# A change to a kernel

A Trainium2 kernel in raw Bass. Each change is traced through the code before it is run; then its result is given, and at the end why.

## The inputs

From the reference program:

~~~python
kernel_name = 'mk_decoder_postln_d1_seqx_r4_18d0d2'
~~~

The reference program's inputs, by name, type and shape:

~~~text
x: float32 [8, 512, 512]
ctx_2048: float32 [8, 64, 512]
mask_BxS2_bk0: bool [8, 64]
L0_attn_wqkv: float32 [1536, 512]
L0_attn_wg: float32 [512, 512]
L0_attn_wo: float32 [512, 512]
L0_attn_gn_weight: float32 [8]
L0_attn_gn_bias: float32 [8]
L0_ffn_w_up_q: int32 [2048, 512]
L0_ffn_w_up_scale: float32 [2048, 8]
L0_ffn_b_up: float32 [2048]
L0_ffn_w_up_lora_a: float32 [512, 16]
L0_ffn_w_up_lora_b: float32 [16, 2048]
L0_ffn_w_down_q: int32 [512, 2048]
L0_ffn_w_down_scale: float32 [512, 32]
L0_ffn_b_down: float32 [512]
L0_ffn_w_down_lora_a: float32 [2048, 16]
L0_ffn_w_down_lora_b: float32 [16, 512]
~~~

## The kernel

This version passes the check below. Parts that the changes do not touch are left out, as marked.

~~~python
import numpy as np
import concourse.bass as bass
from concourse import mybir
from contextlib import ExitStack
F32 = mybir.dt.float32
F32R = mybir.dt.float32r
I32 = mybir.dt.int32
U8 = mybir.dt.uint8
ALU = mybir.AluOpType
ACT = mybir.ActivationFunctionType
AX = mybir.AxisListType
B, S, D = 8, 512, 512
P = 128
NH, HD, ROT = 8, 64, 32
NC = S // P
NK = D // P
NP = NH // 2
M = 64
FF = 2048
NF = FF // P
QB = 64
R = 16
EPS = 1e-5
NEG = 1e30
# ... lines 25 to 32 stand in the diff
def pass_order(ret, proj):
    return PASS_BOTH if ret and proj else PASS_PROJ if proj else PASS_RET
def then_order(ret, proj):
    return THEN_BOTH if ret and proj else THEN_PROJ if proj else THEN_RET
def pass_base(b):
    return 0 if isinstance(b, int) and b < 0 else b * len(PASS_BOTH) + len(PASS_PROJ)
def tables():
    f = np.float32
    inv = (f(1.0) / (f(10000.0) ** (np.arange(0, ROT, 2, dtype=f) / f(ROT)))).astype(f)
    t = np.arange(S, dtype=f)
    ang = (t[:, None] * inv[None, :]).astype(f)
    ang = np.repeat(ang, 2, axis=-1).astype(np.float64)
    base = ((np.arange(0, ROT, 2, dtype=f) + f(0.4 * ROT)) / f(1.4 * ROT)).astype(np.float64)
# ... lines 46 to 50 left out
    for n, s_ in enumerate((sc, 1.0 / sc)):
        rot[:, 0, n] = np.cos(ang) * s_
        rot[:, 1, n] = np.sin(ang) * s_ * sign
    gamma = 1.0 - 2.0 ** (-5.0 - np.arange(NH))
    dist = np.arange(S) - S // 2
    dec = np.stack([gamma[None] ** dist[:, None], gamma[None] ** -dist[:, None]], axis=1)
    tab = np.concatenate([rot.reshape(S, -1), dec.reshape(S, -1)], axis=1)
    tab = tab.reshape(NC, P, -1).transpose(1, 0, 2)
    j, i = np.arange(P)[:, None], np.arange(P)[None, :]
    causal = (j <= i).astype(f)
    heads = np.where((j // HD) == (i // HD), 1.0 / HD, 0.0).astype(f)
    return np.ascontiguousarray(tab.astype(f)), np.concatenate([causal, heads, np.eye(P, dtype=f)], axis=1)
def stacked(a, rows, total):
    out = np.zeros((total, a.shape[1]), a.dtype)
# ... lines 65 to 75 stand in the diff
    eng.wait_ge(sem, value)
class Links:
    def __init__(self, eng, sem, base):
        self.eng, self.sem, self.base, self.n = eng, sem, base, 0
    def __call__(self, ins):
        ins.then_inc(self.sem, 1)
# ... lines 82 to 110 stand in the diff
        self.at[who] += count
        assert self.at[who] <= self.pieces
        return range(first, first + count)
    def load_small(self, eng):
        for dst, src in zip(self.raw, self.source):
            rows, cols = src.shape
            eng.dma_start(dst[0:rows, 0:cols], src).then_inc(self.small_in, 16)
    def load(self, eng):
        slots = len(self.q)
# ... lines 120 to 175 stand in the diff
        def pb(name, shape):
            return stack.enter_context(nc.psum_tensor(name, shape, F32))
        def sem(name):
            return stack.enter_context(nc.semaphore(name))
        wqk_h, wqk_l = w1_h[:, :, 0:2 * D], w1_l[:, :, 0:2 * D]
        wvg_h, wvg_l = w1_h[:, :, 2 * D:4 * D], w1_l[:, :, 2 * D:4 * D]
        wo_h, wo_l = sb("wo_h", [P, NK, D], F32R), sb("wo_l", [P, NK, D], F32R)
        x_raw = sb("x_raw", [P, NK, S])
        x_h, x_l = sb("x_h", [P, NK, S], F32R), sb("x_l", [P, NK, S], F32R)
        x_tok = sb("x_tok", [P, NC, D])
        qk_tok = sb("qk_tok", [P, NC, 2, NH, HD])
        v_tok = sb("v_tok", [P, NC, D])
        q_T, k_T = sb("q_T", [P, NP, S]), sb("k_T", [P, NP, S])
        sc_T = sb("sc_T", [P, 4, NC, P])
        state = sb("state", [P, NC - 1, NP, P])
# ... lines 191 to 197 stand in the diff
        gn_s = sb("gn_s", [P, 2, NP])
        half = sb("half", [P, NC])
        pad = sb("pad", [P, 1])
        bn6 = sb("bn6", [P, NC, 6])
        mv = sb("mv", [P, 2])
# ... lines 203 to 207 left out
        acc = pb("acc", [P, 2, 512])
# ... lines 209 to 211 left out
        wx_in = [sem(f"wx_in{k}") for k in range(NK)]
        wv_in, wg_in, wo_in = sem("wv_in"), sem("wg_in"), sem("wo_in")
        const_in, x_in, xtok_in, x1_out = sem("const_in"), sem("x_in"), sem("xtok_in"), sem("x1_out")
        first_hi, first_lo = sem("first_hi"), sem("first_lo")
        w_hi, w_lo = sem("w_hi"), sem("w_lo")
        xs_hi, xs_lo = sem("xs_hi"), sem("xs_lo")
        init = sem("init")
        qk_done, v_done, g_done, t_done, s_done = map(sem, ("qk_done", "v_done", "g_done", "t_done", "s_done"))
        sc_done, r_done, st_done, o_done = map(sem, ("sc_done", "r_done", "st_done", "o_done"))
        qk_read, rot_done, pas_read, t_read, s_read, sc_read = map(
            sem, ("qk_read", "rot_done", "pas_read", "t_read", "s_read", "sc_read"))
        sq_done, gate_done = sem("sq_done"), sem("gate_done")
        bn_done, ve_done, rs_done, ab_done, aff_done, y_done = map(
            sem, ("bn_done", "ve_done", "rs_done", "ab_done", "aff_done", "y_done"))
        o_read, lnve_done, lnrs_done, x1_done = map(sem, ("o_read", "lnve_done", "lnrs_done", "x1_done"))
# ... lines 227 to 239 stand in the diff
                part(b, True, True, True)
            part(B - 2, True, True, False)
            part(B - 1, True, False, False)
        block = stack.enter_context(nc.Block())
        @block.sync
        def _(sp):
            for k in range(NK):
                rows = slice(k * P, (k + 1) * P)
                sp.dma_start(qk_tok[:, k, :, :, :].rearrange("p a h d -> p (a h d)"), wqkT[rows, :]).then_inc(wx_in[k], 16)
                sp.dma_start(x_raw[:, k, :], xT[0, rows, :]).then_inc(wx_in[k], 16)
            sp.dma_start(tab_s[:, :, :], tab).then_inc(const_in, 16)
            sp.dma_start(cst[:, :], consts).then_inc(const_in, 16)
            for e in range(2):
                for n, g in enumerate((gnw, gnb)):
                    src = g[e:e + 1, :].to_broadcast([HD, NP])
                    sp.dma_start(gn_s[e * HD:(e + 1) * HD, n, :], src).then_inc(const_in, 16)
            sp.dma_start(v_tok[:, :, :], wvgT.rearrange("(k p) n -> p k n", p=P)[:, :, 0:D]).then_inc(wv_in, 16)
            sp.dma_start(gate[:, :, :], wvgT.rearrange("(k p) n -> p k n", p=P)[:, :, D:2 * D]).then_inc(wg_in, 16)
            sp.dma_start(sc_T[:, :, :, :].rearrange("p a c q -> p a (c q)"),
                         woT.rearrange("(k p) n -> p k n", p=P)).then_inc(wo_in, 16)
            def part(b, ret, proj, more):
                if more:
                    if ret:
                        sp.wait_ge(xs_hi, b + 1)
                        sp.wait_ge(xs_lo, b + 1)
                    else:
                        sp.wait_ge(first_hi, NK)
# ... lines 267 to 276 stand in the diff
                    sp.dma_start(x1s[b].rearrange("(c p) n -> p c n", p=P), x_tok[:, :, :]).then_inc(x1_out, 16)
                    sp.wait_ge(x1_out, 16 * (b + 1))
                if proj:
                    sp.dma_start(x_tok[:, :, :], x[b + 1].rearrange("(c p) n -> p c n", p=P)).then_inc(xtok_in, 16)
            run(sp, part)
        @block.tensor
        def _(pe):
# ... lines 284 to 287 left out
            def project_qk(b, c):
                first = isinstance(b, int) and b == 0 and c == 0
                if c == 0:
                    if not (isinstance(b, int) and b == 0):
                        pe.wait_ge(xs_hi, b)
                        pe.wait_ge(xs_lo, b)
# ... lines 294 to 297 left out
                for n in range(2):
                    for k in range(NK):
# ... lines 300 to 302 left out
                        cols = slice(n * D, (n + 1) * D)
# ... lines 304 to 319 left out
            def project_gate(b, p, bank):
# ... lines 321 to 323 left out
                cols = slice(D + p * P, D + (p + 1) * P)
# ... lines 325 to 327 left out
                last.then_inc(g_done, 1)
# ... lines 329 to 341 left out
            def chunk_state(b, c, v3):
# ... lines 343 to 347 left out
                for p in range(NP):
                    cols = slice(p * P, (p + 1) * P)
# ... lines 350 to 353 left out
            def scores(b, h):
# ... lines 355 to 359 left out
                rows = slice(e * HD, (e + 1) * HD)
# ... lines 361 to 365 left out
            def retention(b, p):
# ... lines 367 to 372 left out
                for c in range(NC):
# ... lines 374 to 377 left out
                    for e in range(2):
                        rows = slice(e * HD, (e + 1) * HD)
# ... lines 380 to 400 left out
            def part(b, ret, proj, more):
                order = pass_order(ret, proj)
                def stage(what, n):
# ... lines 404 to 406 left out
                    bank = pass_bank(b, ret, proj, (what, n))
                    if what == "ST":
                        head_stats(b, n, bank)
                    elif what == "V":
# ... lines 411 to 413 left out
                for p in range(NP):
                    if ret and p:
                        scores(b, 2 * p)
                        scores(b, 2 * p + 1)
                    if proj:
# ... lines 419 to 424 stand in the diff
                        retention(b, p)
                    if not proj:
                        prep.products(pe, PIECES_AT_PAIR[p])
                for what, n in then_order(ret, proj):
                    stage(what, n)
                if not proj:
                    prep.products(pe, PIECES_AT_NORM)
                for c in range(NC):
                    if ret:
                        project_out(b, c)
                    if proj and c < NC - 1:
                        chunk_state(b + 1, c, pass_base(b) + order.index(("V", 3)) + 1)
# ... lines 437 to 443 left out
        def _(act):
            for k in range(NK):
                act.wait_ge(wx_in[k], 32)
                nc.scalar.activation(wqk_h[:, k, :], qk_tok[:, k, :, :, :].rearrange("p a h d -> p (a h d)"), ACT.Copy)
                nc.scalar.activation(x_h[:, k, :], x_raw[:, k, :], ACT.Copy).then_inc(first_hi, 1)
            act.wait_ge(wv_in, 16)
            nc.scalar.activation(wvg_h[:, :, 0:D], v_tok[:, :, :], ACT.Copy).then_inc(w_hi, 1)
            act.wait_ge(wg_in, 16)
            nc.scalar.activation(wvg_h[:, :, D:2 * D], gate[:, :, :], ACT.Copy).then_inc(w_hi, 1)
            def norm_pair(b, p):
# ... lines 454 to 456 left out
                nc.scalar.activation(y_t[:, p % 2, :], pret[p % 2][:, :], ACT.Identity, bias=ab_b[:, 0:1],
                                     scale=ab[:, 2:3]).then_inc(aff_done, 1)
            def read_stats(b, p, bank):
                act.wait_ge(st_done, NP * b + p + 1)
                nc.scalar.activation(hm[:, :], bank[:, 0:2], ACT.Copy).then_inc(pas_read, 1)
            def part(b, ret, proj, more):
                order = pass_order(ret, proj)
                def stage(what, i):
                    r = b + 1
                    if what == "T":
                        dst = (q_T, k_T)[i % 2]
                        act.wait_ge(t_done, 2 * NP * r + i + 1)
                        nc.scalar.activation(dst[:, i // 2, :], psc[i % 2][:, :, :], ACT.Copy).then_inc(t_read, 1)
# ... lines 470 to 473 left out
                    elif what == "V":
                        act.wait_ge(v_done, NC * r + i + 1)
                        nc.scalar.activation(v_tok[:, i, :], bank[:, :], ACT.Copy).then_inc(pas_read, 1)
                    else:
                        tmp = sc_T[:, i, :, :].rearrange("p c q -> p (c q)")
                        act.wait_ge(g_done, NP * r + i + 1)
                        if ret:
                            act.wait_ge(y_done, NP * b + i + 1)
                        else:
                            act.wait_ge(w_lo, 3)
                        nc.scalar.activation(tmp, bank[:, :], ACT.Tanh, scale=0.5).then_inc(act_link, 1)
                        nc.scalar.activation(gate[:, i, :], bank[:, :], ACT.Copy).then_inc(pas_read, 1)
                        act.wait_ge(act_link, 2 * NP * r + 2 * i + 1)
                        nc.scalar.activation(tmp, tmp, ACT.Square, bias=1.0, scale=-1.0).then_inc(act_link, 1)
# ... lines 488 to 502 stand in the diff
                        if c == 0:
                            act.wait_ge(wo_in, 16)
                            nc.scalar.activation(wo_h[:, :, :], sc_T[:, :, :, :].rearrange("p a c q -> p a (c q)"),
                                                 ACT.Copy).then_inc(w_hi, 1)
                for what, i in then_order(ret, proj):
                    stage(what, i)
                    if ret and (what, i) == (("V", 2) if proj else ("ST", 3)):
                        norm_pair(b, NP - 1)
                if not proj:
                    prep.hi_parts(act, PIECES_AT_NORM + sum(PIECES_AT_OUT))
                if more:
# ... lines 514 to 519 stand in the diff
            def sub(dst, a, hi):
                return nc.vector.tensor_tensor(dst, a, hi.bitcast(F32), ALU.subtract)
            nc.vector.memset(half[:, :], -0.5).then_inc(init, 1)
            nc.vector.memset(state[:, :, :, :], 0.0).then_inc(dve_link, 1)
            for k in range(NK):
                dve.wait_ge(first_hi, k + 1)
                sub(wqk_l[:, k, :], qk_tok[:, k, :, :, :].rearrange("p a h d -> p (a h d)"), wqk_h[:, k, :])
                sub(x_l[:, k, :], x_raw[:, k, :], x_h[:, k, :]).then_inc(first_lo, 1)
# ... lines 528 to 532 left out
            def weight_lo(n):
                hi, lo, raw_w = ((wvg_h[:, :, 0:D], wvg_l[:, :, 0:D], v_tok[:, :, :]),
# ... lines 535 to 537 left out
                sub(lo, raw_w, hi).then_inc(w_lo, 1)
            def mask_scores(b, h):
# ... lines 540 to 542 left out
                nc.vector.tensor_tensor(sc_T[:, h % 4, :, :], psc[h % 2][:, :, :],
                                        causal.unsqueeze(1).to_broadcast([P, NC, P]), ALU.mult).then_inc(sc_read, 1)
# ... lines 545 to 562 left out
            def pair_variance(b, p, link, st):
                dve.wait_ge(pas_read, st)
# ... lines 565 to 581 left out
            def finish_gate(b, p, link):
                tmp = sc_T[:, p, :, :].rearrange("p c q -> p (c q)")
                dve.wait_ge(sq_done, NP * b + p + 1)
                link(nc.vector.reciprocal(tmp, tmp))
                nc.vector.scalar_tensor_tensor(gate[:, p, :], tmp, -0.125, gate[:, p, :],
                                               ALU.add, ALU.mult).then_inc(gate_done, 1)
# ... lines 588 to 622 left out
            def part(b, ret, proj, more):
                first = isinstance(b, int) and b < 0
                link = Links(dve, dve_link, 1 if first else 1 + LINKS_PROJ + b * (LINKS_PROJ + LINKS_RET))
                order = pass_order(ret, proj)
                st = lambda p: pass_base(b) + order.index(("ST", p)) + 1
                for p in range(NP):
                    if ret and p:
                        mask_scores(b, 2 * p)
                        mask_scores(b, 2 * p + 1)
                        pair_variance(b, p - 1, link, st(p - 1))
                    if proj:
# ... lines 634 to 639 stand in the diff
                        pair_moments(b, p, link)
                        if p:
                            gated(b, p - 1, link)
                    if not proj:
                        prep.dequantise(dve, PIECES_AT_PAIR[p])
                if ret:
                    pair_variance(b, NP - 1, link, st(NP - 1))
                    pair_affine(b, NP - 1, link)
                    gated(b, NP - 1, link)
                if not proj:
                    prep.dequantise(dve, PIECES_AT_NORM)
                for c in range(NC):
                    if proj and c == 0:
                        for p in range(NP - 1):
                            finish_gate(b + 1, p, link)
                    if ret:
# ... lines 656 to 668 stand in the diff
            run(dve, part)
        @block.gpsimd
        def _(pool):
            pool.wait_ge(init, 1)
            pool.wait_ge(const_in, 16 * 6)
            def rotate(b, c):
                pool.wait_ge(qk_read, NC * b + c + 1)
                nc.gpsimd.tensor_tensor(rot_a[:, :, :, :], rot_a[:, :, :, :], rot_b[:, :, :, :],
                                        ALU.add).then_inc(pool_link, 1)
                pool.wait_ge(pool_link, NC * b + c + 1)
                dc = tab_s[:, c, 4 * ROT:4 * ROT + 2 * NH].rearrange("p (a h) -> p a h", a=2)\
                    .unsqueeze(3).to_broadcast([P, 2, NH, ROT])
                nc.gpsimd.tensor_tensor(qk_tok[:, c, :, :, 0:ROT], rot_a[:, :, :, :], dc, ALU.mult).then_inc(rot_done, 1)
            def rstd(b, p):
                pool.wait_ge(ve_done, NP * b + p + 1)
                nc.gpsimd.tensor_tensor(ab[:, 1:2], ab[:, 0:1], half[:, 0:1], ALU.pow).then_inc(rs_done, 1)
            def part(b, ret, proj, more):
                for p in range(NP):
                    if ret and p:
# ... lines 688 to 710 stand in the diff
        def pb(name, shape):
            return stack.enter_context(nc.psum_tensor(name, shape, F32))
        def sem(name):
            return stack.enter_context(nc.semaphore(name))
        NHID = 2
        wd_h, wd_l = sb("wd_h", [P, NF, D], F32R), sb("wd_l", [P, NF, D], F32R)
        w_new = sb("w_new", [P, 4, 512])
        bup_s, bdn_s = sb("bup_s", [P, NF]), sb("bdn_s", [P, D])
        x1 = sb("x1", [P, NC, D])
        x1_T = sb("x1_T", [P, NK, S])
        x2_h, x2_l = sb("x2_h", [P, NK, S], F32R), sb("x2_l", [P, NK, S], F32R)
        x2b = sb("x2b", [P, NC, D])
        hid = sb("hid", [P, 2, S])
        hid_h, hid_l = sb("hid_h", [P, NHID, S], F32R), sb("hid_l", [P, NHID, S], F32R)
        z_out = sb("z_out", [P, 2, D])
# ... lines 726 to 737 left out
        pdn = [pb(f"pdn{i}", [P, 512]) for i in range(NC)]
        pup = [pb(f"pup{i}", [P, 512]) for i in range(2)]
        pxa = [pb(f"pxa{i}", [P, 512]) for i in range(2)]
        x1_in, ctx_inn, z_free = sem("x1_in"), sem("ctx_inn"), [sem("z_free0"), sem("z_free1")]
        init = sem("init2")
        t1_done, sc_done, ta_done, rd_done, t2_done, up_done, dn_done = map(
            sem, ("t1_done", "xsc_done", "ta_done", "rd_done", "t2_done", "up_done", "dn_done"))
        t1_read, ctxh_done, ta_hi, exp_done, t2_hi, hid_done = map(
            sem, ("t1_read", "ctxh_done", "ta_hi", "exp_done", "t2_hi", "hid_done"))
        ctxl_done, mask_done, shift_done, prob_done, ta_lo, rd_read, lnve_done, x2_done, t2_lo, hidl_done = map(
            sem, ("ctxl_done", "mask_done", "shift_done", "prob_done", "ta_lo", "rd_read", "xlnve_done", "x2_done",
                  "t2_lo", "hidl_done"))
        pdn_free, fnve_done, z_done = sem("pdn_free"), sem("fnve_done"), sem("z_done")
# ... lines 751 to 764 stand in the diff
        def run(eng, part):
            part(-1, False, True)
            with eng.Fori(0, B - 1) as b:
                part(b, True, True)
            part(B - 1, True, False)
        @block.sync
        def _(sp):
# ... lines 772 to 790 stand in the diff
                        sp.wait_ge(z_done, NC * b + c + 1)
                        sp.dma_start(out[b, c * P:(c + 1) * P, :], z_out[:, c % 2, :]).then_inc(z_free[c % 2], 16)
            run(sp, part)
            for z in z_free:
                sp.wait_ge(z, 16 * (B * NC // 2 + 1))
        @block.tensor
        def _(pe):
# ... lines 798 to 803 left out
            def transpose_x1(b, k):
                if k == 0:
                    pe.wait_ge(x1_in, 16 * (b + 1))
                if k >= 2:
                    pe.wait_ge(t1_read, NK * b + k - 1)
# ... lines 809 to 811 left out
            def scores(b):
                pe.wait_ge(t1_read, NK * (b + 1))
# ... lines 814 to 825 left out
            def read_memory(b, c):
# ... lines 827 to 832 left out
                rows, ts = slice((c % 2) * M, (c % 2 + 1) * M), slice(c // 2 * P, (c // 2 + 1) * P)
                split3(pxa[c % 2][:, :], p_Th[rows, ts], p_Tl[rows, ts], ctx_h[rows, :], ctx_l[rows, :], True, True).then_inc(rd_done, 1)
            def transpose_x2(b, k):
                if k == 0:
                    pe.wait_ge(x2_done, b + 1)
                if k >= 2:
                    pe.wait_ge(t2_hi, NK * b + k - 1)
                    pe.wait_ge(t2_lo, NK * b + k - 1)
                for c in range(NC):
# ... lines 842 to 854 stand in the diff
            def down(b, f, chunks=range(NC)):
                pe.wait_ge(hidl_done, NF * b + f + 1)
                if f == 0 and first_row(b):
                    pe.wait_ge(prep.w_done, NF)
                    pe.wait_ge(prep.hi_done, NF)
                    pe.wait_ge(prep.lo_done, NF)
                if f == 0 and not first_row(b):
                    pe.wait_ge(pdn_free, NC * b)
                for c in chunks:
                    ts = slice(c * P, (c + 1) * P)
                    last = split3(pdn[c][:, :], hid_h[:, f % NHID, ts], hid_l[:, f % NHID, ts], wd_h[:, f, :],
                                  wd_l[:, f, :], f == 0, f == NF - 1)
                if c == NC - 1:
                    last.then_inc(dn_done, 1)
            def part(b, ffn, xattn):
# ... lines 870 to 881 left out
                for f in range(HEAD, NF):
                    if ffn:
                        up(b, f)
                    beside(f)
                    if ffn:
                        down(b, f - 1)
                    else:
                        prep.products(pe, PIECES_BESIDE.get(f, 0))
# ... lines 890 to 899 stand in the diff
                        if f:
                            down(b + 1, f - 1)
            run(pe, part)
# ... lines 903 to 909 stand in the diff
                if f >= 2 or not first_row(b):
                    act.wait_ge(hidl_done, NF * b + f - 1)
                    act.wait_ge(dn_done, NF * b + f - 1)
                nc.scalar.activation(hid[:, f % 2, :], pup[f % 2][:, :], ACT.Relu, bias=bup_s[:, f:f + 1])
                nc.scalar.activation(hid_h[:, f % NHID, :], pup[f % 2][:, :], ACT.Relu,
                                     bias=bup_s[:, f:f + 1]).then_inc(hid_done, 1)
            def part(b, ffn, xattn):
                r = b + 1
# ... lines 918 to 924 stand in the diff
                        for k in (2 * (f - 5), 2 * (f - 5) + 1):
                            act.wait_ge(t1_done, NK * r + k + 1)
                            nc.scalar.activation(x1_T[:, k, :], pxa[k % 2][:, :], ACT.Copy).then_inc(t1_read, 1)
                    if f == 8:
                        act.wait_ge(shift_done, r + 1)
                        nc.scalar.activation(sm[:, :, :], sm[:, :, :], ACT.Exp).then_inc(exp_done, 1)
                    if f == 9:
                        act.wait_ge(ta_done, r + 1)
                        nc.scalar.activation(p_Th[:, :], pxa[1][:, 0:2 * P], ACT.Copy).then_inc(ta_hi, 1)
                for f in range(HEAD, NF):
                    if ffn:
# ... lines 936 to 939 left out
                if xattn:
                    for k in range(NK):
                        act.wait_ge(t2_done, NK * r + k + 1)
                        nc.scalar.activation(x2_h[:, k, :], pxa[k % 2][:, :], ACT.Copy).then_inc(t2_hi, 1)
# ... lines 944 to 947 left out
        def _(dve):
# ... lines 949 to 978 left out
            def hid_lo(b, f):
                dve.wait_ge(hid_done, NF * b + f + 1)
                if f >= 2 or not first_row(b):
                    dve.wait_ge(dn_done, NF * b + f - 1)
                sub(hid_l[:, f % NHID, :], hid[:, f % 2, :], hid_h[:, f % NHID, :]).then_inc(hidl_done, 1)
            def part(b, ffn, xattn):
                r = b + 1
                first = isinstance(b, int) and b < 0
                link = Links(dve, dve_link, 0 if first else LINKS_X + b * (LINKS_X + LINKS_F))
# ... lines 988 to 994 stand in the diff
                    if f == 9:
                        softmax_sum(r, link)
                        dve.wait_ge(ta_hi, r + 1)
                        sub(p_Tl[:, :], pxa[1][:, 0:2 * P], p_Th[:, :]).then_inc(ta_lo, 1)
                    if 10 <= f < 14:
                        c = f - 10
                        dve.wait_ge(rd_done, NC * r + c + 1)
                        if c == 0:
                            dve.wait_ge(prob_done, 3 * (r + 1))
                        nc.vector.scalar_tensor_tensor(x1[:, c, :], pxa[c % 2][:, :], ssum[:, c:c + 1], x1[:, c, :],
# ... lines 1005 to 1029 left out
                if xattn:
                    for k in range(NK):
                        dve.wait_ge(t2_hi, NK * r + k + 1)
                        sub(x2_l[:, k, :], pxa[k % 2][:, :], x2_h[:, k, :]).then_inc(t2_lo, 1)
                if ffn:
                    dve.wait_ge(dn_done, NF * (b + 1))
                    dve.wait_ge(x2b_done, b + 1)
                    for c in range(NC):
                        nc.vector.tensor_tensor(x2b[:, c, :], pdn[c][:, :], x2b[:, c, :], ALU.add).then_inc(pdn_free, 1)
# ... lines 1039 to 1061 left out
        def _(pool):
# ... lines 1063 to 1065 left out
            def part(b, ffn, xattn):
# ... lines 1067 to 1075 left out
                if xattn:
                    pool.wait_ge(t2_done, NK * (b + 2))
# ... lines 1078 to 1081 left out
                    last.then_inc(x2b_done, 1)
            run(pool, part)
def kernel(**inputs):
# ... lines 1085 to 1091 left out
    w = a["L0_attn_wqkv"].reshape(NH, 3, HD, D)
    wT = w.transpose(3, 1, 0, 2).reshape(D, 3 * D)
    tab, consts = tables()
    arrays = {
        "xT": c(x.transpose(0, 2, 1)), "x": c(x),
        "ctxT": c(a["ctx_2048"].transpose(0, 2, 1)), "ctx_in": c(a["ctx_2048"]),
        "mask": c(a["mask_BxS2_bk0"].reshape(B, 1, M)),
        "wqkT": c(wT[:, 0:2 * D]),
# ... lines 1100 to 1112 stand in the diff
            for k, v in arrays.items()]
    out = nc.dram_tensor("out_0", (B, S, D), F32, kind="ExternalOutput").ap()
    x1s = nc.dram_tensor("x1_scratch", (B, S, D), F32, kind="Internal").ap()
    decoder_kernel(nc, *args, out, x1s)
    r = _run(nc, [{f"in_{k}": v for k, v in arrays.items()}], core_ids=[0])
    return r.results[0]["out_0"]
~~~

## The check

Each version is built for the chip and then run in the instruction-level simulator with its race detector on. The run must end, and the outputs must be finite and agree with the reference within bounds. A version can fail by a data race, a semaphore race, a deadlock, NaN or inf, wrong values, a read of memory that it has not written, or a refusal by the build. The simulator fills memory that was never written with NaN and refuses most reads of bytes that still belong to an earlier tile.

## Change 1, to the kernel above

~~~diff
--- before.py
+++ after.py
@@ -25,8 +25,8 @@
 PASS_PROJ = [("V", c) for c in range(NC)] + [("G", p) for p in range(NP)]
 PASS_BOTH = [("ST", 0), ("ST", 1), ("ST", 2), ("V", 0), ("ST", 3)] + PASS_PROJ[1:]
 PASS_RET = [("ST", p) for p in range(NP)]
-THEN_BOTH = [("V", 0), ("ST", 3), ("T", 0), ("V", 1), ("T", 1), ("V", 2), ("T", 2), ("V", 3), ("T", 3),
-             ("G", 0), ("T", 4), ("G", 1), ("T", 5), ("G", 2), ("T", 6), ("G", 3), ("T", 7)]
+THEN_BOTH = [("V", 0), ("ST", 3), ("V", 1), ("T", 0), ("V", 2), ("T", 1), ("V", 3), ("T", 2), ("G", 0),
+             ("T", 3), ("G", 1), ("T", 4), ("G", 2), ("T", 5), ("G", 3), ("T", 6), ("T", 7)]
 THEN_PROJ = [("V", 3), ("T", 0), ("T", 1), ("G", 0), ("T", 2), ("T", 3), ("G", 1), ("T", 4), ("T", 5),
              ("G", 2), ("T", 6), ("T", 7), ("G", 3)]
 THEN_RET = [("ST", 3)]
@@ -65,11 +65,6 @@
     for r in rows:
         out[r:r + a.shape[0]] = a
     return out
-def selector(tiles):
-    t, q = np.arange(tiles)[:, None], np.arange(P)[None, :]
-    sel = np.zeros((2 * tiles, tiles, P), np.float32)
-    sel[2 * t + q // QB, t, q] = 1.0
-    return sel.reshape(2 * tiles, tiles * P)
 def wait(eng, sem, value):
     if isinstance(value, int) and value <= 0:
         return
@@ -82,29 +77,29 @@
         self.n += 1
         self.eng.wait_ge(self.sem, self.base + self.n)
 def decoder_kernel(nc, xT, x, ctxT, ctx_in, mask, wqkT, wvgT, woT, gnw, gnb, qup, sup, bup, aup, bupl,
-                   qdn, sdn, bdn, adn, bdnl, tab, consts, selup, seldn, out, x1s):
+                   qdn, sdn, bdn, adn, bdnl, tab, consts, out, x1s):
     with nc.sbuf_tensor("w1_h", [P, NK, FF], F32R) as w1_h, nc.sbuf_tensor("w1_l", [P, NK, FF], F32R) as w1_l:
         retention_phase(nc, w1_h, w1_l, xT, x, wqkT, wvgT, woT, gnw, gnb, tab, consts, x1s, qup, sup, aup,
-                        bupl, selup)
-        ffn_rows(nc, w1_h, w1_l, ctxT, ctx_in, mask, bup, qdn, sdn, bdn, adn, bdnl, consts, seldn, x1s, out)
-SK, LK = 64, 64 + R
-S_AT, L_AT = (0, 32), (0, 32, 64)
-PIECES_AT_PAIR, PIECES_AT_NORM, PIECES_AT_OUT = [0, 0, 3, 4], 5, [1, 1, 1, 1]
-PIECES_BESIDE = {6: 2, 7: 2, 8: 2, 9: 1, 10: 1, 11: 1, 12: 1, 13: 2, 14: 2, 15: 2}
+                        bupl)
+        ffn_rows(nc, w1_h, w1_l, ctxT, ctx_in, mask, bup, qdn, sdn, bdn, adn, bdnl, consts, x1s, out)
+LK = 64 + R
+L_AT = (0, 32, 64)
+PIECES_BEFORE_PAIR, PIECES_AT_PAIR, PIECES_AT_NORM, PIECES_AT_OUT = [0, 2, 2, 2], [3, 1, 1, 1], 2, [1, 1, 0, 0]
+PIECES_BESIDE = {5: 2, 6: 2, 7: 2, 8: 2, 9: 1, 10: 1, 11: 1, 12: 1, 13: 1, 14: 2, 15: 1}
 HEAD = 2
-def up_piece(n, qup, w_h, w_l):
+def up_piece(n, qup, sup, w_h, w_l):
     k, f = divmod(n, FF // 512)
     cols = slice(f * 512, (f + 1) * 512)
-    return qup[k * P:(k + 1) * P, cols], f * 512, k * P, w_h[:, k, cols], w_l[:, k, cols]
-def down_piece(t, qdn, w_h, w_l):
-    return qdn[t * P:(t + 1) * P, :], 0, t * P, w_h[:, t, :], w_l[:, t, :]
+    return qup[k * P:(k + 1) * P, cols], sup[2 * k:2 * k + 2, cols], f * 512, k * P, w_h[:, k, cols], w_l[:, k, cols]
+def down_piece(t, qdn, sdn, w_h, w_l):
+    return qdn[t * P:(t + 1) * P, :], sdn[2 * t:2 * t + 2, :], 0, t * P, w_h[:, t, :], w_l[:, t, :]
 class Prep:
-    def __init__(self, nc, sem, name, pieces, q, w, raw, st, scale, lora, source, piece):
-        self.nc, self.pieces, self.q, self.w, self.raw, self.st = nc, pieces, q, w, raw, st
-        self.scale, self.lora, self.source, self.piece = scale, lora, source, piece
+    def __init__(self, nc, sem, name, pieces, q, s, w, raw, st, lora, source, piece):
+        self.nc, self.pieces, self.q, self.s, self.w, self.raw, self.st = nc, pieces, q, s, w, raw, st
+        self.lora, self.source, self.piece = lora, source, piece
         self.small_in, self.q_in = sem(f"{name}_small_in"), [sem(f"{name}_q_in{i}") for i in range(len(q))]
-        (self.st_hi, self.st_lo, self.spread, self.deq_done, self.w_done, self.hi_done, self.lo_done) = (
-            sem(f"{name}_{x}") for x in ("st_hi", "st_lo", "spread", "deq_done", "w_done", "hi_done", "lo_done"))
+        (self.st_hi, self.st_lo, self.lora_done, self.deq_done, self.w_done, self.hi_done, self.lo_done) = (
+            sem(f"{name}_{x}") for x in ("st_hi", "st_lo", "lora_done", "deq_done", "w_done", "hi_done", "lo_done"))
         self.at = {x: 0 for x in ("pe", "dve", "act", "pool")}
     def next(self, who, count):
         first = self.at[who]
@@ -120,56 +115,59 @@
         for n in range(self.pieces):
             if n >= slots:
                 eng.wait_ge(self.deq_done, n - slots + 1)
-            eng.dma_start(self.q[n % slots], self.piece(n)[0]).then_inc(self.q_in[n % slots], 16)
+            q, scales = self.piece(n)[0:2]
+            eng.dma_start(self.q[n % slots], q).then_inc(self.q_in[n % slots], 16)
+            for i in range(P // QB):
+                eng.dma_start(self.s[n % slots][i * QB:(i + 1) * QB, :],
+                              scales[i:i + 1, :].to_broadcast([QB, 512])).then_inc(self.q_in[n % slots], 16)
     def split_small(self, act):
-        act.wait_ge(self.small_in, 64)
+        act.wait_ge(self.small_in, 32)
         for dst, src, of in zip(self.st, self.raw, self.source):
             rows, cols = of.shape
             self.nc.scalar.activation(dst[0:rows, 0:cols], src[0:rows, 0:cols], ACT.Copy).then_inc(self.st_hi, 1)
     def split_small_lo(self, pool):
-        for n, (at, rows) in enumerate(((S_AT[1], SK - S_AT[1]), (L_AT[2], R), (L_AT[1], R))):
+        for n, at in enumerate((L_AT[2], L_AT[1])):
             pool.wait_ge(self.st_hi, n + 1)
-            part = (slice(at, at + rows), slice(0, self.source[n].shape[1]))
+            part = (slice(at, at + R), slice(0, self.source[n].shape[1]))
             self.nc.gpsimd.tensor_tensor(self.st[n][part], self.raw[n][part], self.st[n][part].bitcast(F32),
                                          ALU.subtract).then_inc(self.st_lo, 1)
+            pool.wait_ge(self.st_lo, n + 1)
     def products(self, pe, count):
         for n in self.next("pe", count):
             if n == 0:
-                pe.wait_ge(self.st_hi, 4)
-                pe.wait_ge(self.st_lo, 3)
-            banks = len(self.scale)
+                pe.wait_ge(self.st_hi, 2)
+                pe.wait_ge(self.st_lo, 2)
+            banks = len(self.lora)
             if n >= banks:
                 pe.wait_ge(self.w_done, n - banks + 1)
-            _, cols, a, _, _ = self.piece(n)
-            s_st, b_st, a_st, sel = self.st
-            self.nc.tensor.matmul(self.scale[n % banks], sel[0:SK, a:a + P], s_st[0:SK, cols:cols + 512],
-                                  start=True, stop=True)
+            _, _, cols, a, _, _ = self.piece(n)
+            b_st, a_st = self.st
             self.nc.tensor.matmul(self.lora[n % banks], a_st[0:LK, a:a + P], b_st[0:LK, cols:cols + 512],
-                                  start=True, stop=True).then_inc(self.spread, 1)
+                                  start=True, stop=True).then_inc(self.lora_done, 1)
     def dequantise(self, dve, count):
         for n in self.next("dve", count):
-            slots, banks = len(self.q), len(self.scale)
+            slots, banks = len(self.q), len(self.lora)
             w = self.w[n % len(self.w)]
-            dve.wait_ge(self.q_in[n % slots], 16 * (n // slots + 1))
-            dve.wait_ge(self.spread, n + 1)
+            dve.wait_ge(self.q_in[n % slots], 16 * 3 * (n // slots + 1))
             if n >= len(self.w):
                 dve.wait_ge(self.lo_done, n - len(self.w) + 1)
-            self.nc.vector.scalar_tensor_tensor(w, self.q[n % slots], -7.5, self.scale[n % banks],
+            self.nc.vector.scalar_tensor_tensor(w, self.q[n % slots], -7.5, self.s[n % slots],
                                                 ALU.add, ALU.mult).then_inc(self.deq_done, 1)
             dve.wait_ge(self.deq_done, n + 1)
+            dve.wait_ge(self.lora_done, n + 1)
             self.nc.vector.tensor_tensor(w, w, self.lora[n % banks], ALU.add).then_inc(self.w_done, 1)
     def hi_parts(self, act, count):
         for n in self.next("act", count):
             act.wait_ge(self.w_done, n + 1)
-            self.nc.scalar.activation(self.piece(n)[3], self.w[n % len(self.w)], ACT.Copy).then_inc(self.hi_done, 1)
+            self.nc.scalar.activation(self.piece(n)[4], self.w[n % len(self.w)], ACT.Copy).then_inc(self.hi_done, 1)
     def lo_parts(self, pool, count):
         for n in self.next("pool", count):
             pool.wait_ge(self.hi_done, n + 1)
-            _, _, _, hi, lo = self.piece(n)
+            hi, lo = self.piece(n)[4:6]
             self.nc.gpsimd.tensor_tensor(lo, self.w[n % len(self.w)], hi.bitcast(F32),
                                          ALU.subtract).then_inc(self.lo_done, 1)
 def retention_phase(nc, w1_h, w1_l, xT, x, wqkT, wvgT, woT, gnw, gnb, tab, consts, x1s, qup, sup, aup,
-                    bupl, selup):
+                    bupl):
     with ExitStack() as stack:
         def sb(name, shape, dt=F32):
             return stack.enter_context(nc.sbuf_tensor(name, shape, dt))
@@ -191,7 +189,7 @@
         gate = sb("gate", [P, NP, S])
         y_h, y_l = sb("y_h", [P, NP, S], F32R), sb("y_l", [P, NP, S], F32R)
         y_t = sb("y_t", [P, 2, S])
-        a_st, sel_st = sb("a_st", [LK, D], F32R), sb("sel_st", [SK, NK * P], F32R)
+        a_raw, a_st = sb("a_raw", [LK, D]), sb("a_st", [LK, D], F32R)
         rot_a, rot_b = sb("rot_a", [P, 2, NH, ROT]), sb("rot_b", [P, 2, NH, ROT])
         tab_s = sb("tab_s", [P, NC, 4 * ROT + 2 * NH])
         cst = sb("cst", [P, 3 * P])
@@ -227,13 +225,13 @@
         act_link, dve_link, pool_link = sem("act_link"), sem("dve_link"), sem("pool_link")
         raw = qk_tok[:, :, :, :, :].rearrange("p c a h d -> p (c a h d)")
         prep = Prep(nc, sem, "up", NK * (FF // 512),
-                    q=[x_raw[:, n, :].bitcast(I32) for n in range(4)], w=[raw[:, n * 512:(n + 1) * 512] for n in range(4)],
-                    raw=[raw[:, 0:2048], raw[:, 2048:4096], rot_a[:, :, :, :].rearrange("p a h d -> p (a h d)"),
-                         rot_b[:, :, :, :].rearrange("p a h d -> p (a h d)")],
-                    st=[x_h[:, :, :].rearrange("p k t -> p (k t)"), x_l[:, :, :].rearrange("p k t -> p (k t)"),
-                        a_st[:, :], sel_st[:, :]],
-                    scale=[acc[:, 0, :]], lora=[acc[:, 1, :]], source=[sup, bupl, aup, selup],
-                    piece=lambda n: up_piece(n, qup, w1_h, w1_l))
+                    q=[x_raw[:, n, :].bitcast(I32) for n in range(4)],
+                    s=[raw[:, 2048 + n * 512:2048 + (n + 1) * 512] for n in range(4)],
+                    w=[raw[:, n * 512:(n + 1) * 512] for n in range(4)],
+                    raw=[x_raw[:, :, :].rearrange("p k t -> p (k t)"), a_raw[:, :]],
+                    st=[x_h[:, :, :].rearrange("p k t -> p (k t)"), a_st[:, :]],
+                    lora=[acc[:, n, :] for n in range(2)], source=[bupl, aup],
+                    piece=lambda n: up_piece(n, qup, sup, w1_h, w1_l))
         def run(eng, part):
             part(-1, False, True, True)
             with eng.Fori(0, B - 2) as b:
@@ -267,10 +265,14 @@
                         sp.wait_ge(first_lo, NK)
                     sp.dma_start(x_raw[:, :, :], xT[b + 2].rearrange("(k p) t -> p k t", p=P)).then_inc(x_in, 16)
                 if proj and not more:
+                    sp.wait_ge(xs_hi, B - 1)
+                    sp.wait_ge(xs_lo, B - 1)
+                    prep.load_small(sp)
+                if not proj:
+                    sp.wait_ge(prep.st_hi, 2)
+                    sp.wait_ge(prep.st_lo, 2)
                     sp.wait_ge(t_done, 2 * NP * B)
                     sp.wait_ge(s_done, (NC - 1) * B)
-                    prep.load_small(sp)
-                if not proj:
                     prep.load(sp)
                 if ret:
                     sp.wait_ge(x1_done, b + 1)
@@ -419,6 +421,8 @@
                         project_qk(b + 1, p)
                         if not ret and p:
                             stage("V", p - 1)
+                    if not proj:
+                        prep.products(pe, PIECES_BEFORE_PAIR[p])
                     if ret and p:
                         stage("ST", p - 1)
                     if ret:
@@ -488,15 +492,15 @@
                         act.wait_ge(act_link, 2 * NP * r + 2 * i + 2)
                         nc.scalar.activation(tmp, tmp, ACT.Identity, bias=4.0).then_inc(sq_done, 1)
                 if ret:
+                    if not proj:
+                        prep.hi_parts(act, PIECES_AT_PAIR[0])
                     for p in range(NP - 1):
                         stage("ST", p)
+                        if not proj:
+                            prep.hi_parts(act, PIECES_BEFORE_PAIR[p + 1])
                         norm_pair(b, p)
-                        if not proj and p == NP - 3:
-                            prep.split_small(act)
                         if not proj:
-                            prep.hi_parts(act, PIECES_AT_PAIR[p])
-                    if not proj:
-                        prep.hi_parts(act, PIECES_AT_PAIR[NP - 1])
+                            prep.hi_parts(act, PIECES_AT_PAIR[p + 1])
                 elif proj:
                     for c in range(NP - 1):
                         stage("V", c)
@@ -514,6 +518,9 @@
                     act.wait_ge(x_in, 16 * (b + 2))
                     act.wait_ge(g_done, NP * (b + 2))
                     nc.scalar.activation(x_h[:, :, :], x_raw[:, :, :], ACT.Copy).then_inc(xs_hi, 1)
+                elif proj:
+                    act.wait_ge(g_done, NP * B)
+                    prep.split_small(act)
             run(act, part)
         @block.vector
         def _(dve):
@@ -634,6 +641,8 @@
                         rotate(b + 1, p)
                         if not ret and p < 3:
                             weight_lo(p)
+                    if not proj:
+                        prep.dequantise(dve, PIECES_BEFORE_PAIR[p])
                     if ret:
                         if p:
                             pair_affine(b, p - 1, link)
@@ -656,13 +665,15 @@
                         residual(b, c)
                     if proj and c < NC - 1:
                         add_state(b + 1, c)
-                    if proj and c == 1:
+                    if proj and ret and c == 1:
                         finish_gate(b + 1, NP - 1, link)
                     if not proj:
                         prep.dequantise(dve, PIECES_AT_OUT[c])
                 if proj:
                     mask_scores(b + 1, 0)
                     mask_scores(b + 1, 1)
+                if proj and not ret:
+                    finish_gate(b + 1, NP - 1, link)
                 if ret:
                     layer_norm(b, link)
                 assert link.n == LINKS_PROJ * proj + LINKS_RET * ret
@@ -688,23 +699,23 @@
                         rstd(b, p - 1)
                     if proj:
                         rotate(b + 1, p)
-                    if not proj and p == NP - 2:
-                        prep.split_small_lo(pool)
-                    if not proj and p:
-                        prep.lo_parts(pool, PIECES_AT_PAIR[p - 1])
+                    else:
+                        prep.lo_parts(pool, PIECES_BEFORE_PAIR[p] + PIECES_AT_PAIR[p])
                 if ret:
                     rstd(b, NP - 1)
                 if not proj:
-                    prep.lo_parts(pool, PIECES_AT_PAIR[NP - 1] + PIECES_AT_NORM + sum(PIECES_AT_OUT))
+                    prep.lo_parts(pool, PIECES_AT_NORM + sum(PIECES_AT_OUT))
                 if more:
                     pool.wait_ge(xs_hi, b + 2)
                     nc.gpsimd.tensor_tensor(x_l[:, :, :], x_raw[:, :, :], x_h[:, :, :].bitcast(F32),
                                             ALU.subtract).then_inc(xs_lo, 1)
+                elif proj:
+                    prep.split_small_lo(pool)
                 if ret:
                     pool.wait_ge(lnve_done, b + 1)
                     nc.gpsimd.tensor_tensor(ln_rs[:, :], ln_ve[:, :], half[:, :], ALU.pow).then_inc(lnrs_done, 1)
             run(pool, part)
-def ffn_rows(nc, wu_h, wu_l, ctxT, ctx_in, mask, bup, qdn, sdn, bdn, adn, bdnl, consts, seldn, x1s, out):
+def ffn_rows(nc, wu_h, wu_l, ctxT, ctx_in, mask, bup, qdn, sdn, bdn, adn, bdnl, consts, x1s, out):
     with ExitStack() as stack:
         def sb(name, shape, dt=F32):
             return stack.enter_context(nc.sbuf_tensor(name, shape, dt))
@@ -751,14 +762,13 @@
         lnrs_done, x2b_done, fnrs_done = sem("xlnrs_done"), sem("x2b_done"), sem("fnrs_done")
         dve_link, bias_in = sem("dve_link2"), sem("bias_in")
         prep = Prep(nc, sem, "down", NF,
-                    q=[t[:, n, :].bitcast(I32) for t in (hid, z_out) for n in range(2)],
+                    q=[x2b[:, n, :].bitcast(I32) for n in range(4)],
+                    s=[t[:, n, :] for t in (hid, z_out) for n in range(2)],
                     w=[w_new[:, n, :] for n in range(4)],
-                    raw=[x1_T[:, 0, :], x1_T[:, 1, :], x2b[:, :, :].rearrange("p c n -> p (c n)"),
-                         w_new[:, :, :].rearrange("p n c -> p (n c)")],
-                    st=[hid_h[:, 0, :], hid_h[:, 1, :], x2_l[:, :, :].rearrange("p k t -> p (k t)"),
-                        x2_h[:, :, :].rearrange("p k t -> p (k t)")],
-                    scale=[pdn[0][:, :], pdn[1][:, :]], lora=[pdn[2][:, :], pdn[3][:, :]],
-                    source=[sdn, bdnl, adn, seldn], piece=lambda n: down_piece(n, qdn, wd_h, wd_l))
+                    raw=[x1_T[:, NK - 1, :], w_new[:, :, :].rearrange("p n c -> p (n c)")],
+                    st=[hid_h[:, 0, :], x2_l[:, :, :].rearrange("p k t -> p (k t)")],
+                    lora=[t[:, :] for t in pdn], source=[bdnl, adn],
+                    piece=lambda n: down_piece(n, qdn, sdn, wd_h, wd_l))
         block = stack.enter_context(nc.Block())
         def first_row(b):
             return isinstance(b, int) and b == 0
@@ -772,19 +782,21 @@
             for n, z in enumerate(z_free):
                 cols = slice(n * HD, (n + 1) * HD)
                 sp.dma_start(ident_s[:, cols], consts[:, 2 * P + n * HD:2 * P + (n + 1) * HD]).then_inc(z, 16)
+            prep.load_small(sp)
             sp.dma_start(bup_s[:, :], bup).then_inc(bias_in, 16)
             sp.dma_start(bdn_s[:, :], bdn.to_broadcast([P, D])).then_inc(bias_in, 16)
             def part(b, ffn, xattn):
                 if xattn:
                     if ffn:
-                        sp.wait_ge(x2b_done, b + 1)
-                    sp.dma_start(x1[:, :, :], x1s[b + 1].rearrange("(c p) n -> p c n", p=P)).then_inc(x1_in, 16)
+                        sp.wait_ge(rd_done, NC * (b + 1))
                     sp.dma_start(ctx_T[:, :, :], ctxT[b + 1].rearrange("(k p) m -> p k m", p=P)).then_inc(ctx_inn, 16)
                     for half in range(2):
                         sp.dma_start(ctx_s[half * M:(half + 1) * M, :], ctx_in[b + 1]).then_inc(ctx_inn, 16)
                     sp.dma_start(mask_s[:, :], mask[b + 1].to_broadcast([P, M])).then_inc(ctx_inn, 16)
+                    if ffn:
+                        sp.wait_ge(x2b_done, b + 1)
+                    sp.dma_start(x1[:, :, :], x1s[b + 1].rearrange("(c p) n -> p c n", p=P)).then_inc(x1_in, 16)
                     if not ffn:
-                        prep.load_small(sp)
                         prep.load(sp)
                 if ffn:
                     for c in range(NC):
@@ -842,13 +854,13 @@
                     last = nc.tensor.transpose(pxa[k % 2][:, c * P:(c + 1) * P], x1[:, c, k * P:(k + 1) * P], ident_s[:, :])
                 last.then_inc(t2_done, 1)
             def up(b, f):
-                if f == 0:
-                    pe.wait_ge(t2_hi, NK * (b + 1))
-                    pe.wait_ge(t2_lo, NK * (b + 1))
                 if f >= 2 or not first_row(b):
                     pe.wait_ge(hid_done, NF * b + f - 1)
                 fs = slice(f * P, (f + 1) * P)
                 for k in range(NK):
+                    if f == 0:
+                        pe.wait_ge(t2_hi, NK * b + k + 1)
+                        pe.wait_ge(t2_lo, NK * b + k + 1)
                     last = split3(pup[f % 2][:, :], wu_h[:, k, fs], wu_l[:, k, fs], x2_h[:, k, :], x2_l[:, k, :],
                                   k == 0, k == NK - 1)
                 last.then_inc(up_done, 1)
@@ -890,10 +902,8 @@
                 for k in range(NK):
                     if xattn:
                         transpose_x2(b + 1, k)
-                    if ffn and 1 <= k < 3:
-                        down(b, NF - 1, [k - 1])
-                if ffn:
-                    down(b, NF - 1, [2, 3])
+                    if ffn and k:
+                        down(b, NF - 1, ([0, 1], [2], [3])[k - 1])
                 if xattn:
                     for f in range(HEAD):
                         up(b + 1, f)
@@ -903,7 +913,7 @@
         @block.scalar
         def _(act):
             prep.split_small(act)
-            act.wait_ge(prep.st_lo, 3)
+            act.wait_ge(prep.st_lo, 2)
             act.wait_ge(bias_in, 32)
             def relu(b, f):
                 act.wait_ge(up_done, NF * b + f + 1)
@@ -918,7 +928,7 @@
                 def beside(f):
                     if not xattn:
                         return
-                    if f == 3:
+                    if f == 4:
                         act.wait_ge(ctx_inn, 64 * (r + 1))
                         nc.scalar.activation(ctx_h[:, :], ctx_s[:, :], ACT.Copy).then_inc(ctxh_done, 1)
                     if 5 <= f < 7:
@@ -988,7 +998,7 @@
                 def beside(f):
                     if not xattn:
                         return
-                    if f == 3:
+                    if f == 4:
                         masks(r, link)
                     if f == 7:
                         softmax_shift(r, link)
@@ -1100,13 +1110,13 @@
         "wvgT": c(_np.concatenate([wT[:, 2 * D:], a["L0_attn_wg"].T], axis=1)),
         "woT": c(a["L0_attn_wo"].T),
         "gnw": c(a["L0_attn_gn_weight"].reshape(NP, 2).T), "gnb": c(a["L0_attn_gn_bias"].reshape(NP, 2).T),
-        "qup": c(a["L0_ffn_w_up_q"].T), "sup": stacked(a["L0_ffn_w_up_scale"].T, S_AT, SK),
+        "qup": c(a["L0_ffn_w_up_q"].T), "sup": c(a["L0_ffn_w_up_scale"].T),
         "bup": c(a["L0_ffn_b_up"].reshape(NF, P).T),
         "aup": stacked(a["L0_ffn_w_up_lora_a"].T, L_AT, LK), "bupl": stacked(a["L0_ffn_w_up_lora_b"], L_AT, LK),
-        "qdn": c(a["L0_ffn_w_down_q"].T), "sdn": stacked(a["L0_ffn_w_down_scale"].T, S_AT, SK),
+        "qdn": c(a["L0_ffn_w_down_q"].T), "sdn": c(a["L0_ffn_w_down_scale"].T),
         "bdn": c(a["L0_ffn_b_down"].reshape(1, D)),
         "adn": stacked(a["L0_ffn_w_down_lora_a"].T, L_AT, LK), "bdnl": stacked(a["L0_ffn_w_down_lora_b"], L_AT, LK),
-        "tab": tab, "consts": consts, "selup": stacked(selector(NK), S_AT, SK), "seldn": stacked(selector(NF), S_AT, SK),
+        "tab": tab, "consts": consts,
     }
     nc = _bacc.Bacc("TRN2", target_bir_lowering=False, num_devices=1)
     args = [nc.dram_tensor(f"in_{k}", v.shape, _mybir.dt.from_np(v.dtype), kind="ExternalInput").ap()
~~~

### Trace

1. The diff, in order.
 - `THEN_BOTH`: T stages move later among V and G.
 - `selector`, `sel_st` and the scale matmul go. Scales arrive by broadcast DMA into new `s` slots.
 - `Prep`: `small_in` 32, `st_hi` 2, `st_lo` 2; `spread` becomes `lora_done`; `dequantise` waits for it later.
 - Up prep: `s` in `raw[2048:4096]`, `a_raw` new, `lora` on both `acc` banks.
 - SP, ACT and pool: the small load, already in part B-2, gets other waits, and the splits move into part B-2; piece tables are redistributed.
 - DVE: `finish_gate(b + 1, 3)` moves for the part without `ret`.
 - Down prep: q in `x2b`, s in `hid`/`z_out`, raw in `x1_T[:, 3]`/`w_new`, lora on four `pdn` banks.
 - SP loads ctx before x1; `up` waits per k; `down(b, 15)` is regrouped; ctx work moves to f == 4.

2. `THEN_BOTH`. Does the bank rotation or T order break? Its V/ST/G order is V0, ST3, V1, V2, V3, G0..G3, the same as in the unchanged `PASS_BOTH`; T stays 0..7 on `psc[i % 2]`. PE and ACT both iterate `then_order`. `norm_pair(b, 3)` follows V2, after ST3 and ahead of G3, whose ACT stage waits `y_done`. No cycle appears.

3. Row layout. `stacked` puts copies at 0, 32 and 64. `split_small_lo` subtracts in b at 64 and in a at 32. The product over 80 rows is a_hi·b_hi + a_lo·b_hi + a_hi·b_lo. Pool operands start together at 64 or 32, all in SBUF. `LK` = 80 rows are all written, zeros included.

4. Up small load. `sp.wait_ge(xs_hi, B - 1)` and `xs_lo`: parts -1..B-3 have `more`, so 7 increments each with B = 8, and 7 is the awaited value. Thus `x_raw` is free. `bupl` is 80×2048 and fits the flattened `x_raw`; `aup` 80×512 fits `a_raw`. ACT waits `g_done` NP*B = 32 before overwriting `x_h`; that counts the final gate projection, and the Trainium skill's PSUM page says matmuls complete in program order, so earlier `x_h` readers are finished too. The pool's earlier read of `x_h` is covered by SP's `xs_lo` wait through `small_in`.

5. Up slots. `raw` has 4096 floats: w takes 0..2047, s takes 2048..4095. SP waits `t_done` 2*NP*B and `s_done` 3*B, closing the readers of `qk_tok`, and `st_hi` 2, `st_lo` 2 before q lands over the raw b in `x_raw`. Piece n issues three DMAs of 16 on `q_in[n % 4]`; DVE waits 48*(n//4+1): 48 for n=0, 48 for n=3, 192 for n=15. Refill n=4 waits `deq_done` 1, whose instruction read both q and s. No later DMA can fill an earlier count.

6. Scale values. `sup` is 8×2048, so `sup[2*k:2*k+2, cols]` gives one row per 64 partitions, the old selector's `2 * t + q // QB`. For down, 32 rows, `sdn[2*t:2*t+2]`. The tuple now has six entries; indices 4 and 5 are hi and lo, matching `hi_parts` and `lo_parts`. The arithmetic (q - 7.5)·s + lora is unchanged.

7. Up schedule: can the last part deadlock? Counts: before 0,2,2,2, at pair 3,1,1,1, norm 2, out 1,1: 16 pieces.
 - p=0: PE n=0..2; n=2 waits `w_done` 1. DVE does 0..2 with four w slots free; ACT `hi_parts(3)`, pool `lo_parts(3)`.
 - p=1: PE n=3,4 wait `w_done` 2 and 3, already due from p=0, then issues ST0. DVE `pair_variance(0)`, then n=3 and n=4; n=4 waits `lo_done` 1, due from pool p=0. ACT: ST0, hi 3,4, norm 0, hi 5; pool `rstd(0)`, lo 3..5. DVE reaches `pair_affine(0)` and then n=5.
 - p=2: PE 6,7 wait `w_done` 5,6; n=8 follows ST1 and waits 7. DVE n=7 waits `lo_done` 4, in pool p=1.
 - p=3 and after: n=11 waits `w_done` 10; n=13 waits `lo_done` 10, in pool p=3; n=15 waits `lo_done` 12. Every wait points to earlier work.

8. `acc` early use. Products now start at pair 0. Could a reader of B-1's projection remain? Products wait `st_hi` 2, which ACT raises after every B-2 stage; T transposes ran after rotation, which read `acc`. The full T waits are left out, but product 0's q/k readers precede `t_done`-bearing work. Bank reuse waits `w_done` n-1, after the lora read.

9. `finish_gate` move. In part -1, `mask_scores` 0 and 1 write `sc_T` 0 and 1; pairs 0..2 were already finished at c == 0, and pair 3 lives in `sc_T` 3. Link count is unchanged, so the assertion holds. PE scores need no `gate_done` in the visible lines.

10. Down buffers. Does a new q, s or raw overlap something live? ACT waits `st_lo` 2 before it can write `x1_T[:, 3]` at f = 6. `hid_h[:, 0]` and `x2_l` hold b and a until `up` and `t2_lo`, both after all products on PE. `hid` as s is read by DVE before its `t2_lo` increments, and `up(0, 0)` waits those. `x2b` as q: pool's final write waits `t2_done`, behind `x2_done` and behind pool's own lo pieces.

11. Down `w_new`: raw a lies there, and `dequantise` no longer waits `lora_done` before its first write of w. Can DVE write `w_new[:, 0, :]` while ACT or pool still reads raw a? `q_in` does not order this. Pieces begin at f = 5, and DVE runs `masks(r, link)` at f == 4 beside ACT's `ctxh_done`, which ACT raises only after `act.wait_ge(prep.st_lo, 2)`. `ctxl_done` sits in DVE's group of semaphores, so a `ctxh_done` wait there would close it. The body of `masks` is left out; the printed lines show no failure, but this remains the thinnest spot.

12. Down counts: 2·4 + 5·1 + 2 + 1 = 16. Four lora banks: n waits `w_done` n-3; `down(0, 0)` waits `w_done` 16 before touching `pdn`.

13. ctx reload waits `rd_done` NC*(b+1): reading memory needed scores, masks and ctx splits of that row, so `ctx_T`, `ctx_s` and `mask_s` are free. x1 still waits `x2b_done`. `up` waits reach NK*b+4 at k=3, equal to the old total. `down(b, 15)` increments `dn_done` only on the group with c = 3.

14. Space: `a_raw` replaces `sel_st`, 2 KiB per partition each.

15. No failure follows from the printed lines. The riskiest new access is DVE's first write of `w_new`, ordered by ACT's `st_lo` wait ahead of `ctxh_done`, provided `masks` consumes it. The forecast is a pass, with a data race as the main alternative.

Verdict before the run: it passes the check (chance of passing: 77 in 100).

### Result

The version passed the check.

## Why change 1 passed

A near version failed with a data race:

~~~text
RaceCondition: Serialization hazard (Pool instruction with Q7 core 0 reading SBUF partitions 32-47 then Pool instruction with Q7 core 2 reading SBUF partitions 32-47): the earlier instruction is Pool instruction #112 and engine Pool is only synchronized with Pool instructions through #110 when the current instruction issues; two Q7 cores both reading, or both writing, the same 16 SBUF partitions at the same time can corrupt data and hang the Pool engine (seen on trn2 hardware). Make the Pool engine wait for the earlier instruction's completion before it issues the current one.
Earlier instruction:
[cut]
~~~

From that version to this one:

~~~diff
--- before.py
+++ after.py
@@ -132,4 +132,5 @@
             self.nc.gpsimd.tensor_tensor(self.st[n][part], self.raw[n][part], self.st[n][part].bitcast(F32),
                                          ALU.subtract).then_inc(self.st_lo, 1)
+            pool.wait_ge(self.st_lo, n + 1)
     def products(self, pe, count):
         for n in self.next("pe", count):
~~~

The weakest place is the tail of `split_small_lo`. Its two Pool subtracts start at `L_AT[2]` = 64 and `L_AT[1]` = 32, each over `R` = 16 rows. Counted from the start partition, core 0 serves each, so the second has core 0 read partitions 32-47. A following Pool instruction that starts at partition 0 has core 2 read the same partitions.

Change 1 moved the up-phase call to the end of the part with `proj` and no `more`. The next Pool instruction there is the `ln_rs` pow, which waits only `lnve_done`, and no printed line ties that to `st_lo`. In the kernel before, the next Pool instruction after the splits was the pow of `rstd(b, 2)`, because `lo_parts` got `PIECES_AT_PAIR[1]` = 0 pieces at p = 2. That pow waits `ve_done`; the line that raises it is left out, but if it stands in `pair_variance(b, 2)`, DVE reaches it only after dequantising three pieces, whose products wait `st_lo`.

The added `pool.wait_ge(self.st_lo, n + 1)` makes Pool wait for each subtract. Without it the near version failed: Pool was synchronized only through #110, and the earlier instruction was #112, with core 0 then core 2 reading 32-47. Core 0 on 32-47 fits the second subtract, and the added wait on it removes the fault; that the later instruction is that pow is inferred, since the message's instruction text is cut. The two-core rule comes from the message; the GPSIMD page likewise says consecutive Pool instructions are no barrier between cores.

On a chip. No chip run of this version is shown, and a pass in the simulator leaves that open.

The trace in hindsight. The forecast was right, but the trace did not reach the line that decides the case. Step 3 checked only that "Pool operands start together at 64 or 32" and step 1 did not list the added `st_lo` wait; no step asked which core the next Pool instruction puts on partitions 32-47. Step 15's "The riskiest new access is DVE's first write of `w_new`" is false as a ranking: the near run broke at the Pool subtracts.

The printed counts hold on recount: 16 up pieces, 16 down pieces, 7 `xs_hi` increments, 192 for n=15.

Step 11 guessed at the body of `masks`, and steps 8 and 13 rested partly on left-out lines. The pass shows no race reported there in the simulator, without showing which line orders them.

To carry over. When a Pool instruction on a few partitions starting above 0 is moved in front of a different Pool instruction, work out which core each puts on the shared 16 partitions and find the wait on the first one's completion before the second issues.
